# A change to a kernel

A Trainium2 kernel in raw Bass. Each change is traced through the code before it is run; then its result is given, and at the end why.

## The inputs

The reference program's inputs, by name, type and shape:

~~~text
x: float32 [100000, 128]
src: int32 [50000]
dst: int32 [50000]
edge_attr_64: float32 [50000, 64]
edge_type_64: int32 [50000]
edge_weight: float32 [50000]
L0_gnn_weight: float32 [128, 128]
L0_gnn_weight_edge: float32 [64, 128]
L0_gnn_bias: float32 [128]
L1_gnn_W: float32 [2, 128, 64]
L1_gnn_b: float32 [2, 64]
L1_gnn_fc: float32 [2, 64, 1]
L1_gnn_bf: float32 [2]
L1_gnn_a_src: float32 [2, 64]
L1_gnn_a_dst: float32 [2, 64]
L2_gnn_W_self: float32 [128, 128]
L2_gnn_b_self: float32 [128]
L2_gnn_W_msg: float32 [128, 128]
L2_gnn_b_msg: float32 [128]
L2_gnn_rel_emb: float32 [64, 128]
L2_gnn_gamma: float32 [128]
L2_gnn_beta: float32 [128]
L3_gnn_Wq: float32 [128, 128]
L3_gnn_bq: float32 [128]
L3_gnn_Wk: float32 [128, 128]
L3_gnn_bk: float32 [128]
L3_gnn_Wv: float32 [128, 128]
L3_gnn_bv: float32 [128]
L3_gnn_Wd: float32 [8, 1]
L3_gnn_bd: float32 [8]
L3_gnn_Wo: float32 [128, 128]
L3_gnn_bo: float32 [128]
~~~

## The kernel

This version passes the check below. Parts that the changes do not touch are left out, as marked.

~~~python
import numpy as np
from contextlib import ExitStack
import concourse.bass as bass
from concourse import mybir
F32 = mybir.dt.float32
I32 = mybir.dt.int32
BF16 = mybir.dt.bfloat16
ALU = mybir.AluOpType
ACT = mybir.ActivationFunctionType
AX = mybir.AxisListType
P = 128
N = 100000
E = 50000
C = 128
D = 64
HEADS = 8
HD = C // HEADS
U = 8
NB = -(-E // (P * U))
T = NB * U
EP = P * T
FULL = E // T
REST = E - FULL * T
SKIP = 1 << 20
BIG = 1e30
EPS = 1e-5
LO = 512
HI = 256
ALPHA = 0.2
FLAGS = 5
CONT, FIRST, RSQRT, RDEG, TYPE = range(FLAGS)
SLICE_PARTS, SLICES = 80, 50
assert NB == SLICES - 1
assert NB % 2 == 1 and FULL == P - 1
class Step:
    def __init__(self, k, par, slot=None):
        self.k, self.par, self.blk, self.slot = k, par, 2 * k + par, slot
    def ago(self, n):
        at = self.par - n
        return Step(self.k + at // 2, at % 2, None if self.slot is None else (self.slot - n) % 4)
    def within(self, blocks):
        return not isinstance(self.blk, int) or 0 <= self.blk < blocks
def sweep(eng, body, blocks=NB, lag=0):
    body(Step(0, 0))
    body(Step(0, 1))
    pairs_end = (blocks - 3) // 2
    with eng.Fori(1, pairs_end) as k:
        body(Step(k, 0))
        body(Step(k, 1))
    for blk in range(2 * pairs_end, blocks + lag):
        body(Step(blk // 2, blk % 2))
def sweep_by_4(eng, body, blocks, lag):
    for blk in range(4):
        body(Step(blk // 2, blk % 2, blk))
    with eng.Fori(1, blocks // 4 - 1) as k:
        for slot in range(4):
            body(Step(2 * k + slot // 2, slot % 2, slot))
    for blk in range(blocks // 4 * 4 - 4, blocks + lag):
        body(Step(blk // 2, blk % 2, blk % 4))
def wait(eng, sem, value):
    if not isinstance(value, int) or value > 0:
        eng.wait_ge(sem, value)
def settle(eng, sem):
    eng.sem_inc(sem, 1)
class Chain:
    def __init__(self, sem, per):
        self.sem, self.per = sem, per
    def at(self, step):
        self.base, self.n = step.blk * self.per, 0
    def base_of(self, step):
        return step.blk * self.per
    def done(self, instruction):
        instruction.then_inc(self.sem, 1)
        self.n += 1
        assert self.n <= self.per
        return self.base + self.n
    def end(self, step):
        return (step.blk + 1) * self.per
class Line:
    def __init__(self, eng, sem):
        self.eng, self.sem, self.n = eng, sem, 0
# ... lines 82 to 85 left out
def middle(vector, n):
    return vector.unsqueeze(1).to_broadcast([vector.shape[0], n, vector.shape[1]])
# ... lines 88 to 105 left out
class Phase:
    def __init__(self, K, name):
        self.K, self.name = K, name
# ... lines 109 to 120 left out
    def sem(self, name):
        self.sems.append(self.K.nc.alloc_semaphore(f"{self.name}_{name}"))
        return self.sems[-1]
    def block(self):
        return self.stack.enter_context(self.K.nc.Block())
def declare(K):
    K.X = dram(K, "node_states", (N + EP, C))
    K.HOP = dram(K, "hop1_rows", (N, D))
    K.AGG = dram(K, "relation_rows", (N, C))
# ... lines 130 to 187 left out
def setup_tables(K):
    nc, A = K.nc, K.A
    with Phase(K, "setup") as ph:
# ... lines 191 to 222 left out
        def _(pool):
            pool.memset(K.ones[:, :], 1.0).then_inc(consts, 1)
            pool.memset(K.eps[:, :], EPS).then_inc(consts, 1)
            pool.iota(K.iota64[:, :], pattern=[[1, D]], base=0, channel_multiplier=0,
                      allow_small_or_imprecise_dtypes=True).then_inc(consts, 1)
            pool.wait_ge(consts, 1)
            for target, compare, step in ((K.ident, ALU.is_equal, 1), (K.below, ALU.is_gt, 1),
                                          (K.above, ALU.is_gt, -1)):
                pool.affine_select(out=target[:, :], in_=K.ones[:, :], compare_op=compare, fill=0.0,
                                   base=0, pattern=[[step, P]], channel_multiplier=-step).then_inc(consts, 1)
# ... lines 233 to 238 left out
        def _(pe):
            pe.wait_ge(consts, 6)
            pe.wait_ge(weights_loaded, 16 * 11)
            for n, (source, rows, _) in enumerate(turns):
                wait(pe, copied, n)
                pe.transpose(pT[:, 0:rows], source[0:rows, :], K.ident[0:rows, 0:rows]).then_inc(pe_step, 1)
# ... lines 245 to 248 left out
        def _(dve):
            line = Line(dve, dve_step)
            for n, (_, rows, target) in enumerate(turns):
                dve.wait_ge(pe_step, n + 1)
                dve.tensor_copy(target, pT[:, 0:rows]).then_inc(copied, 1)
            for n, (_, _, target) in enumerate(products):
                dve.wait_ge(pe_step, len(turns) + n + 1)
                dve.tensor_copy(target[:, :], pT[0:D, 0:C]).then_inc(copied, 1)
# ... lines 257 to 259 left out
            for a, target in ((K.vec["L1_gnn_a_dst"], K.w1[:, 2 * D:2 * D + 2]),
                              (K.vec["L1_gnn_a_src"], K.w1r[:, :])):
                line(dve.tensor_tensor(prod[:, :], K.w1[:, 0:C], a[:, :], ALU.mult))
                line(dve.tensor_reduce(target, prod[:, :].rearrange("p (h d) -> p h d", h=2), AX.X, ALU.add))
            b1, fc, bf = K.vec["L1_gnn_b"], K.vec["L1_gnn_fc"], K.vec["L1_gnn_bf"]
            line(dve.tensor_tensor(t1[:, :], b1[:, :], fc[:, :], ALU.mult))
            line(dve.tensor_reduce(t3[:, :], t1[:, :].rearrange("p (h d) -> p h d", h=2), AX.X, ALU.add))
# ... lines 267 to 278 left out
def sort_by_dst(K):
    nc = K.nc
    with Phase(K, "check") as ph:
# ... lines 282 to 294 left out
        def _(dve):
# ... lines 296 to 298 left out
            dve.tensor_reduce(fall_count[:, :], falls[:, :], AX.X, ALU.add).then_inc(counted, 1)
# ... lines 300 to 305 left out
def load_payload(sp, payload, table):
    return sp.dma_start(payload[:, :, :].rearrange("p t c -> p (t c)"),
                        bass.AP(table.tensor, 0, [[T * 4, P], [1, (T + 2) * 4]]))
def gather_features(K):
    nc = K.nc
    with Phase(K, "features") as ph:
# ... lines 312 to 314 left out
        rows = ph.sb("rows", [P, 2, U, D])
        loaded, numbered, settled = ph.sem("loaded"), ph.sem("numbered"), ph.sem("settled")
        index_in, gathered, stored = ([ph.sem(f"{n}{i}") for i in range(2)] for n in ("index_in", "gathered", "stored"))
# ... lines 318 to 329 left out
        def _(pool):
            def step(b):
                wait(pool, index_in[b.par], 16 * (b.k + 1))
                wait(pool, stored[b.par], 16 * b.k)
                settle(pool, settled)
                gather_rows(pool, K.A["edge_attr_64"], index, b.par, rows, gathered)
            sweep(pool, step)
        @block.sync
        def _(sp):
            load_payload(sp, payload, K.BY_DST).then_inc(loaded, 16)
            sp.wait_ge(numbered, 1)
            def step(b):
# ... lines 342 to 344 left out
                sp.dma_start(K.EDGE.rearrange("(p t) d -> p t d", p=P)[:, bass.ds(b.blk * U, U), :],
                             rows[:, b.par, :, :]).then_inc(stored[b.par], 16)
            sweep(sp, step)
            for i in range(2):
                sp.wait_ge(stored[i], 16 * uses(NB, i))
def sort_edges(K, name, key, target):
# ... lines 351 to 355 left out
    with Phase(K, name) as ph:
        load = [ph.sb(f"load{n}", [P, T, 4], I32) for n in range(2)]
# ... lines 358 to 382 left out
        before = ph.ps("before", [P, LO])
# ... lines 384 to 393 left out
        def _(sp):
            if by_src:
                sp.wait_ge(pads_set, 2)
                with nc.allow_non_contiguous_dma(reason="four fields of an edge side by side"):
                    for n, name in enumerate(("src", "dst", "edge_type_64", "edge_weight")):
                        a = A[name].bitcast(I32) if name == "edge_weight" else A[name]
                        sp.dma_start(load[0][0:FULL, :, n:n + 1],
# ... lines 401 to 404 left out
                body = K.BY_DST[1:EP + 1, :].rearrange("(p t) c -> p (t c)", p=P)
                sp.dma_start(body, load[0][:, :, :].rearrange("p t c -> p (t c)")).then_inc(by_dst, 16)
# ... lines 407 to 409 left out
            else:
                sp.dma_start(load[0][:, :, :].rearrange("p t c -> p (t c)"),
                             target[1:EP + 1, :].rearrange("(p t) c -> p (t c)", p=P)).then_inc(loaded, 16)
# ... lines 413 to 419 left out
        def _(act):
# ... lines 421 to 426 left out
            X, FEATURES, HOP, AGG = flat(K.X[0:N, :]), flat(K.EDGE[0:E, :]), flat(K.HOP[:, :]), flat(K.AGG[:, :])
            spare = K.X[N:N + EP, :].rearrange("(p t) d -> p (t d)", p=P)
            def copies(blk):
                act.dma_start(cut(X, blk), cut(x, blk)).then_inc(tables_set, 16)
# ... lines 431 to 438 left out
            def fill_step(b):
                wait(act, passes[1]["places"], 2 * b.blk)
                fills(b.blk)
                act.dma_start(spare[:, bass.ds(b.blk * U * C, U * C)], zeros[:, 0:U * C]).then_inc(tables_set, 16)
# ... lines 443 to 450 left out
        def _(pool):
            if by_src:
                pool.memset(zeros[:, :], 0.0).then_inc(filled, 1)
                pool.tensor_copy(fill[:, :, :], middle(K.vec["L2_gnn_b_self"][:, :], 25)).then_inc(filled, 1)
                pool.memset(edge_row[:, :], -1).then_inc(pads_set, 1)
                pool.memset(load[0][:, :, :], 0).then_inc(consts, 1)
                pool.wait_ge(consts, 1)
                pool.memset(load[0][:, :, 0:2], N).then_inc(pads_set, 1)
            else:
                pool.wait_ge(loaded, 16)
                pool.iota(load[0][:, :, 3], pattern=[[1, T]], base=0, channel_multiplier=T).then_inc(consts, 1)
# ... lines 462 to 469 left out
            pool.affine_select(out=tri[:, :], in_=K.ones[:, :], compare_op=ALU.is_ge, fill=0.0,
                               base=0, pattern=[[1, P]], channel_multiplier=-1).then_inc(consts, 1)
# ... lines 472 to 484 left out
        def _(dve):
# ... lines 486 to 488 left out
            for n, (width, op, amount) in enumerate(((LO, ALU.bitwise_and, LO - 1),
                                                     (HI, ALU.logical_shift_right, 9))):
                sems, source = passes[n], load[n]
# ... lines 492 to 507 left out
                dve.wait_ge(sems["before"], 1)
                line(dve.tensor_copy(begins[:, 0:width], before[:, 0:width]))
                dve.sem_inc(sems["copied"], 1)
                dve.wait_ge(sems["before"], 2)
# ... lines 512 to 565 left out
        def _(pe):
            pe.wait_ge(consts, 8)
            for n, width in enumerate((LO, HI)):
# ... lines 569 to 582 left out
                    .then_inc(sems["before"], 1)
                pe.wait_ge(sems["copied"], 2)
                pe.matmul(before[:, 0:width], K.ones[:, :], counts[:, 0:width], start=True, stop=True)\
                    .then_inc(sems["before"], 1)
                pe.wait_ge(sems["begun"], 1)
                def sums(b):
                    for u in range(U):
                        wait(pe, sems["ranked"], b.blk * U + u - 3)
                        wait(pe, sems["hot"], b.blk * U + u + 1)
                        settle(pe, pe_settled)
                        bank = running[:, u % 4, 0:width]
                        mine = ident[:, bass.ds(b.blk * 2 + u // GROUP, 1)].to_broadcast([P, P])
                        pe.matmul(bank, mine, begins_hi[:, 0:width], start=True, stop=False)
                        pe.matmul(bank, mine, begins_lo[:, 0:width], start=False, stop=False)
                        for earlier in range(u // GROUP * GROUP, u):
                            pe.matmul(bank, ones[:, :], onehot[:, earlier, 0:width], start=False, stop=False)
                        pe.matmul(bank, tri[:, :], onehot[:, u, 0:width], start=False, stop=True)\
                            .then_inc(sems["summed"], 1)
                sweep(pe, sums)
def order_tables(K):
    nc = K.nc
    with Phase(K, "tables") as ph:
# ... lines 605 to 615 left out
        rows = ph.ps("rows", [P, 2, P])
# ... lines 617 to 638 left out
        def _(act):
            for n, (o, _, _, _) in enumerate(orders):
# ... lines 641 to 644 left out
                act.activation(deg[:, :], carry[:, :], ACT.Identity, bias=begun[:, :]).then_inc(act_step, 1)
# ... lines 646 to 682 left out
                line(dve.tensor_tensor(d["add"][:, :], t1[:, :], spare[:, :], ALU.add))
# ... lines 684 to 708 left out
        last = chain.done(dve.bn_stats(bn[:, u, :], x[:, u, :]))
# ... lines 710 to 712 left out
    last = chain.done(dve.tensor_tensor(small["m2"], bn[:, 0:n, 2], bn[:, 0:n, 5], ALU.add))
    dve.wait_ge(chain.sem, last)
    last = chain.done(dve.tensor_tensor(small["sq"], small["diff"], small["diff"], ALU.mult))
# ... lines 716 to 718 left out
    last = chain.done(dve.reciprocal(small["rstd"], small["std"]))
# ... lines 720 to 723 left out
def stage_index(sp, buffer, source, b, sem):
    sp.dma_start(buffer[:, b.par, :], source[:, bass.ds(b.blk * U, U)]).then_inc(sem[b.par], 16)
def gather_rows(pool, table, index, par, rows, sem):
    for u in range(U):
        pool.indirect_dma_start(rows[:, par, u, :], None, table,
                                bass.IndirectOffsetOnAxis(ap=index[:, par, u:u + 1], axis=0)).then_inc(sem[par], 16)
def scatter_rows(pool, table, index, par, rows, sem, accumulate=False):
    for u in range(U):
        at = bass.IndirectOffsetOnAxis(ap=index[:, par, u:u + 1], axis=0)
        put_rows(pool, table, at, rows[:, par, u, :], accumulate).then_inc(sem[par], 16)
def put_rows(pool, table, at, rows, accumulate):
    if accumulate:
        return pool.indirect_dma_start(table, at, rows, None, bounds_check=table.shape[0] - 1,
                                       oob_is_err=True, compute_op=ALU.add)
    return pool.indirect_dma_start(table, at, rows, None, bounds_check=table.shape[0] - 1, oob_is_err=False)
# ... lines 739 to 744 left out
def edge_sum_layer(K, name, relational):
    nc, A, d = K.nc, K.A, K.order["d"]
    W = C + D
    source = K.X[0:N, :] if relational else A["x"]
    w, we = (K.wmsg, K.wrel) if relational else (K.w0, K.w0e)
    bias = K.bias2 if relational else K.vec["L0_gnn_bias"]
    target, put, put_first = (K.AGG[:, :], d["put"], d["put_first"]) if relational else \
        (K.X[:, :], d["add"], d["add_first"])
    scale = RDEG if relational else RSQRT
    with Phase(K, name) as ph:
        index = ph.sb("index", [P, 2, U], I32)
        put_index = ph.sb("put_index", [P, 2, U], I32)
        rows = ph.sb("rows", [P, 2, U, C])
# ... lines 758 to 762 left out
        result = ph.sb("result", [P, 2, U, C])
        bn = ph.sb("bn", [P, U, 6])
        small = small_tiles(ph, "norm", U)
# ... lines 766 to 768 left out
        def pair(n):
            return [ph.sem(f"{n}{i}") for i in range(2)]
# ... lines 771 to 776 left out
        sums = Chain(state, 2 * U)
# ... lines 778 to 782 left out
        def _(sp):
# ... lines 784 to 788 left out
            def step(b):
                ahead = b.ago(-2)
                if not relational:
                    wait(sp, state, sums.end(b.ago(2)))
# ... lines 793 to 803 left out
        def _(pool):
# ... lines 805 to 823 left out
            put_rows(pool, target, at, result[:, 1, 0, :], not relational).then_inc(first_sem, 16)
            pool.wait_ge(first_sem, 16)
        @block.scalar
        def _(act):
            def step(b):
# ... lines 829 to 832 left out
                wait(act, state, sums.end(b.ago(2)))
# ... lines 834 to 849 left out
        def _(pe):
# ... lines 851 to 861 left out
            def step(b):
                wait(pe, state, sums.end(b))
# ... lines 864 to 884 left out
        def _(dve):
            dve.memset(states[:, 1, U - 1, :], 0.0).then_inc(cleared, 1)
            dve.memset(head[:, :], 0.0).then_inc(cleared, 1)
            def statistics(b):
                stats.at(b)
                wait(dve, gathered[b.par], 16 * U * (b.k + 1))
                if relational:
                    wait(dve, state, sums.end(b.ago(2)))
# ... lines 893 to 900 left out
            def load_flags(b):
                wait(dve, state, sums.end(b.ago(2)))
# ... lines 903 to 907 left out
            def running_sums(b):
# ... lines 909 to 916 left out
                for u in range(U):
                    before = states[:, b.par, u - 1, :] if u else states[:, 1 - b.par, U - 1, :]
                    message = messages[:, b.par, u, :]
                    wait(dve, state, sums.base + 2 * u - 1)
# ... lines 921 to 923 left out
                    wait(dve, state, sums.base + 2 * u)
# ... lines 925 to 948 left out
            dve.wait_ge(state, sums.per * NB)
# ... lines 950 to 960 left out
def attention_inputs(K):
    nc, d = K.nc, K.order["s"]
    with Phase(K, "att_in") as ph:
        sides = ("far", "near")
        index = {s: ph.sb(f"index_{s}", [P, 2, U], I32) for s in sides}
        rows = {s: ph.sb(f"rows_{s}", [P, 2, U, C]) for s in sides}
        hidden = {s: ph.sb(f"hidden_{s}", [P, 2, U, C]) for s in sides}
# ... lines 968 to 976 left out
        def pair(n):
            return [ph.sem(f"{n}{i}") for i in range(2)]
        index_in, gathered, stored = pair("index_in"), pair("gathered"), pair("stored")
# ... lines 980 to 987 left out
        def _(sp):
# ... lines 989 to 999 left out
            def store(b):
                wait(sp, out, outs.end(b))
                for i, table in enumerate((K.H0, K.H1)):
                    sp.dma_start(table.rearrange("(p t) d -> p t d", p=P)[:, bass.ds(b.blk * U, U), :],
                                 heads[:, b.par, i, :, :]).then_inc(stored[b.par], 16)
            sweep(sp, step, lag=1)
            for i in range(2):
                sp.wait_ge(stored[i], 32 * uses(NB, i))
# ... lines 1008 to 1061 left out
        def _(dve):
# ... lines 1063 to 1073 left out
            def results(b):
                outs.at(b)
                wait(dve, mixed, 2 * (b.blk + 1))
                wait(dve, stored[b.par], 32 * b.k)
# ... lines 1078 to 1097 left out
def attention_weights(K):
    nc, d = K.nc, K.order["s"]
    with Phase(K, "att_w") as ph:
# ... lines 1101 to 1108 left out
        rows = ph.ps("rows", [P, 2, P])
        sums_ps = ph.ps("sums", [P, 2])
# ... lines 1111 to 1116 left out
        def _(pe):
            for n, (_, op) in enumerate(rounds):
                pe.wait_ge(ends_ready, n + 1)
                if op == "max":
                    pe.matmul(rows[:, 0, :], K.ones[:, :], diag[:, 0, :], start=True, stop=True)
                    pe.matmul(rows[:, 1, :], K.ones[:, :], diag[:, 1, :], start=True, stop=True)\
# ... lines 1123 to 1133 left out
        def _(dve):
# ... lines 1135 to 1138 left out
            for target, source in ((cut, cont[:, :]), (back_cut, back[:, :]), (first_cut, first[:, :]),
                                   (last_cut, d["last_seg"][:, :]), (later_cut, d["to_later"][:, :]),
                                   (earlier_cut, d["from_earlier"][:, :])):
                line(dve.tensor_scalar(target[:, :], source, BIG, -BIG, ALU.mult, ALU.add))
# ... lines 1143 to 1152 left out
            def segment_total(values, op):
# ... lines 1154 to 1168 left out
                if op == "max":
                    for m, (mask, target, edge_cut) in enumerate(((earlier_cut, in1, first_cut),
                                                                  (later_cut, in2, last_cut))):
                        line(dve.tensor_tensor(t2[:, :], mask[:, :], rows[:, m, :], ALU.add))
                        line(dve.tensor_reduce(target[:, :], t2[:, :], AX.X, ALU.max))
                        line(dve.tensor_scalar(t1[:, :], edge_cut[:, :], target[:, :], None, ALU.add))
# ... lines 1175 to 1194 left out
def running(dve, chain, b, states, messages, flags, head):
    chain.at(b)
    for u in range(U):
        before = states[:, b.par, u - 1, :] if u else states[:, 1 - b.par, U - 1, :]
        message = messages[:, b.par, u, :]
        wait(dve, chain.sem, chain.base + 2 * u - 1)
        chain.done(dve.scalar_tensor_tensor(states[:, b.par, u, :], before, flags[:, b.par, u, CONT:CONT + 1],
                                            message, ALU.mult, ALU.add))
        wait(dve, chain.sem, chain.base + 2 * u)
        chain.done(dve.scalar_tensor_tensor(head[:, :], message, flags[:, b.par, u, FIRST:FIRST + 1],
                                            head[:, :], ALU.mult, ALU.add))
def attention_hop1(K):
    nc, d = K.nc, K.order["s"]
    with Phase(K, "hop1") as ph:
# ... lines 1209 to 1214 left out
        def pair(n):
            return [ph.sem(f"{n}{i}") for i in range(2)]
        put_in, rows_in, flags_in, sent = (pair(n) for n in ("put_in", "rows_in", "flags_in", "sent"))
# ... lines 1218 to 1220 left out
        weighed, sums = Chain(weigh, 1), Chain(state, 2 * U)
        block = ph.block()
        @block.sync
        def _(sp):
# ... lines 1225 to 1227 left out
            def step(b):
                wait(sp, state, sums.end(b.ago(2)))
                sp.dma_start(messages[:, b.par, :, :],
                             K.H1.rearrange("(p t) d -> p t d", p=P)[:, bass.ds(b.blk * U, U), :])\
                    .then_inc(rows_in[b.par], 16)
                sp.dma_start(flags[:, b.par, :, :], d["flags"][:, bass.ds(b.blk * U, U), :])\
                    .then_inc(flags_in[b.par], 16)
                if b.ago(1).within(NB):
                    put_stage(b.ago(1))
            sweep(sp, step)
            put_stage(Step(NB // 2, 0))
        @block.gpsimd
        def _(pool):
            def step(b):
                wait(pool, put_in[b.par], 16 * (b.k + 1))
                wait(pool, state, sums.end(b))
# ... lines 1244 to 1249 left out
            at = bass.IndirectOffsetOnAxis(ap=d["put_first"][:, 0:1], axis=0)
# ... lines 1251 to 1253 left out
        def _(pe):
            pe.wait_ge(state, sums.per * NB)
# ... lines 1256 to 1258 left out
        def _(dve):
            dve.memset(states[:, 1, U - 1, :], 0.0).then_inc(cleared, 1)
            dve.memset(head[:, :], 0.0).then_inc(cleared, 1)
            def step(b):
# ... lines 1263 to 1269 left out
                weighed.done(dve.tensor_tensor(m, m, inner(K.att[1][:, bass.ds(b.blk * U, U)], D), ALU.mult))
                wait(dve, weigh, weighed.end(b))
                running(dve, sums, b, states, messages, flags, head)
# ... lines 1273 to 1275 left out
            dve.wait_ge(state, sums.per * NB)
            dve.tensor_tensor(states[:, 1, 0, :], over_ps[:, :], head[:, :], ALU.add).then_inc(cleared, 1)
def attention_hop2(K):
    nc, d = K.nc, K.order["s"]
    b1, fc, bf = K.vec["L1_gnn_b"], K.vec["L1_gnn_fc"], K.vec["L1_gnn_bf"]
    with Phase(K, "hop2") as ph:
# ... lines 1282 to 1285 left out
        result = ph.sb("result", [P, 2, U, C])
# ... lines 1287 to 1293 left out
        def pair(n):
            return [ph.sem(f"{n}{i}") for i in range(2)]
        index_in, put_in, rows_in, flags_in, gathered, sent = (
            pair(n) for n in ("index_in", "put_in", "rows_in", "flags_in", "gathered", "sent"))
# ... lines 1298 to 1300 left out
        weighed, sums = Chain(weigh, 2), Chain(state, 2 * U)
# ... lines 1302 to 1305 left out
        def _(sp):
            stage_index(sp, index, d["far"], Step(0, 0), index_in)
            stage_index(sp, index, d["far"], Step(0, 1), index_in)
# ... lines 1309 to 1311 left out
            def step(b):
                wait(sp, state, sums.end(b.ago(2)))
                sp.dma_start(messages[:, b.par, :, 0:D],
                             K.H0.rearrange("(p t) d -> p t d", p=P)[:, bass.ds(b.blk * U, U), :])\
                    .then_inc(rows_in[b.par], 16)
                sp.dma_start(flags[:, b.par, :, :], d["flags"][:, bass.ds(b.blk * U, U), :])\
                    .then_inc(flags_in[b.par], 16)
                if b.ago(1).within(NB):
                    put_stage(b.ago(1))
                if b.ago(-2).within(NB):
# ... lines 1322 to 1324 left out
            put_stage(Step(NB // 2, 0))
        @block.gpsimd
        def _(pool):
            def gather(b):
                wait(pool, index_in[b.par], 16 * (b.k + 1))
                wait(pool, state, sums.end(b.ago(2)))
                settle(pool, settled)
                for u in range(U):
                    pool.indirect_dma_start(messages[:, b.par, u, D:C], None, K.HOP[:, :],
                                            bass.IndirectOffsetOnAxis(ap=index[:, b.par, u:u + 1], axis=0))\
                        .then_inc(gathered[b.par], 16)
            def step(b):
                if b.ago(-2).within(NB):
# ... lines 1338 to 1341 left out
                scatter_rows(pool, K.X[:, :], put_index, b.par, result, sent, accumulate=True)
            gather(Step(0, 0))
            gather(Step(0, 1))
# ... lines 1345 to 1348 left out
            at = bass.IndirectOffsetOnAxis(ap=d["add_first"][:, 0:1], axis=0)
            put_rows(pool, K.X[:, :], at, result[:, 1, 0, :], True).then_inc(last_sem, 16)
            pool.wait_ge(last_sem, 16)
        @block.tensor
        def _(pe):
            pe.wait_ge(state, sums.per * NB)
# ... lines 1355 to 1367 left out
        def _(dve):
            dve.memset(states[:, 1, U - 1, :], 0.0).then_inc(cleared, 1)
            dve.memset(head[:, :], 0.0).then_inc(cleared, 1)
            def message_sums(b):
# ... lines 1372 to 1378 left out
                for i in range(2):
                    m = messages[:, b.par, :, i * D:(i + 1) * D]
                    weighed.done(dve.tensor_tensor(m, m, inner(K.att[i][:, bass.ds(b.blk * U, U)], D), ALU.mult))
                wait(dve, weigh, weighed.end(b))
                running(dve, sums, b, states, messages, flags, head)
            def rows_out(step_done, sem, s, v, n, wait_gate):
# ... lines 1385 to 1387 left out
                last = step_done(dve.tensor_tensor(v, s, middle(b1[:, :], n), ALU.add))
                dve.wait_ge(sem, last)
                settle(dve, settled_dve)
                last = step_done(dve.copy_predicated(v, m, middle(b1[:, :], n)))
                dve.wait_ge(sem, last)
                last = step_done(dve.tensor_tensor(w, v, middle(fc[:, :], n), ALU.mult))
                dve.wait_ge(sem, last)
                last = step_done(dve.tensor_reduce(g.rearrange("p u h -> p (u h)"), halves(w), AX.X, ALU.add))
                dve.wait_ge(sem, last)
                step_done(dve.tensor_tensor(g, g, middle(bf[:, :], n), ALU.add))
# ... lines 1398 to 1402 left out
                last = step_done(dve.scalar_tensor_tensor(w, w, ALPHA, middle(K.c1[:, :], n),
# ... lines 1404 to 1406 left out
            def finish(b):
                posts.at(b)
                wait(dve, state, sums.end(b))
                wait(dve, sent[b.par], 16 * U * b.k)
                wait(dve, post, posts.base_of(b))
                rows_out(posts.done, post, states[:, b.par, :, :], result[:, b.par, :, :], U,
# ... lines 1413 to 1418 left out
            dve.wait_ge(sent[1], 16 * U * uses(NB, 1))
            dve.wait_ge(post, posts.per * NB)
            line = Chain(ends, 9)
            line.at(Step(0, 0))
            dve.tensor_tensor(states[:, 1, 0, :], over_ps[:, :], head[:, :], ALU.add).then_inc(cleared, 1)
            dve.wait_ge(cleared, 3)
            rows_out(line.done, ends, states[:, 1, 0:1, :], result[:, 1, 0:1, :], 1,
                     lambda: dve.wait_ge(gated, NB + 1))
NP = 125
R = 10
NODE_BLOCKS = N // (NP * R)
assert NODE_BLOCKS * NP * R == N
SPLIT = 112
def layer2_nodes(K):
    nc = K.nc
# ... lines 1434 to 1440 stand in the diff
        act_out = buf("act_out")
        offset = ph.sb("offset", [NP, C])
        half = ph.sb("half", [NP, R])
        bn = ph.sb("bn", [NP, 2, R, 6])
        small = [{k: ph.sb(f"n{i}_{k}", [NP, R])[:, :] for k in
                  ("diff", "sum", "m2", "sq", "q", "std", "rstd", "nmr")} for i in range(2)]
        turned_ps = ph.ps("turned_ps", [P, 3, 512])
        mixed_ps = ph.ps("mixed_ps", [P, 3, 512])
        def pair(n):
            return [ph.sem(f"{n}{i}") for i in range(2)]
        x_in, agg_in, stored = pair("x_in"), pair("agg_in"), pair("stored")
        added, based, gelu, normed1, normed2 = (ph.sem(n) for n in (
            "added", "based", "gelu", "normed1", "normed2"))
        turned, copied, mixed, ready, settled, joined, scaled1, scaled2 = (ph.sem(n) for n in (
            "turned", "copied", "mixed", "ready", "settled", "joined", "scaled1", "scaled2"))
        sums1, sums2 = (Chain(ph.sem(n), R + 5) for n in ("sums1", "sums2"))
        roots1, roots2 = (Chain(ph.sem(n), 2) for n in ("roots1", "roots2"))
        outs = Chain(ph.sem("out"), 2)
        block = ph.block()
        view = lambda t: t.rearrange("(p r) d -> p r d", p=NP)
        X, AGG, OUT = view(K.X[0:N, :]), view(K.AGG[:, :]), view(K.out)
        parts = (slice(0, SPLIT), slice(SPLIT, NP))
        banks = [(m, min(4, R - 4 * m)) for m in range(3)]
# ... lines 1464 to 1486 stand in the diff
        @block.gpsimd
        def _(pool):
            pool.memset(half[:, :], -0.5).then_inc(ready, 1)
            pool.tensor_tensor(offset[:, :], K.vec["L2_gnn_beta"][0:NP, :], K.vec["L3_gnn_bo"][0:NP, :], ALU.add)\
                .then_inc(ready, 1)
# ... lines 1492 to 1498 stand in the diff
                wait(pool, sums.sem, sums.end(b))
                wait(pool, normed, b.blk)
                settle(pool, settled)
                last = roots.done(pool.tensor_scalar(sm["std"], sm["q"], 1.0 / C, EPS, ALU.mult, ALU.add))
# ... lines 1503 to 1525 stand in the diff
                before, older = b.ago(1), b.ago(2)
                if b.within(NODE_BLOCKS):
# ... lines 1528 to 1534 stand in the diff
                    for m, n in banks:
                        last = act.activation(act_out[:, before.par, 4 * m:4 * m + n, :],
                                              mixed_ps[0:NP, m, 0:n * C].rearrange("p (u c) -> p u c", c=C), ACT.Gelu)
                    last.then_inc(gelu, 1)
                if b.within(NODE_BLOCKS):
                    wait(act, turned, b.blk + 1)
                    wait(act, mixed, b.blk)
                    for m, n in banks:
                        last = act.activation(turned_sb[:, m, 0:n * NP], turned_ps[:, m, 0:n * NP], ACT.Copy)
# ... lines 1544 to 1550 stand in the diff
            def step(b):
                wait(pe, normed1, b.blk + 1)
                wait(pe, copied, b.blk)
                for u in range(R):
                    last = pe.transpose(turned_ps[:, u // 4, u % 4 * NP:(u % 4 + 1) * NP],
                                        hidden[:, b.par, u, :], K.ident[0:NP, 0:NP])
                last.then_inc(turned, 1)
                wait(pe, gelu, b.blk)
                wait(pe, agg_in[b.par], 32 * (b.k + 1))
                for m, n in banks:
                    pe.matmul(mixed_ps[0:NP, m, 0:n * C], K.ident[0:NP, 0:NP],
                              agg[:, b.par, 4 * m:4 * m + n, :].rearrange("p u c -> p (u c)"), start=True, stop=False)
                wait(pe, copied, b.blk + 1)
                for u in range(R):
                    last = pe.matmul(mixed_ps[0:NP, u // 4, u % 4 * C:(u % 4 + 1) * C],
                                     turned_sb[:, u // 4, u % 4 * NP:(u % 4 + 1) * NP],
                                     K.wself[:, :], start=False, stop=u % 4 == 3 or u == R - 1)
                last.then_inc(mixed, 1)
            sweep_by_4(pe, step, NODE_BLOCKS, 0)
        @block.vector
        def _(dve):
            def sums(b, c, i, rows, scaled):
                c.at(b)
                wait(dve, scaled, b.blk)
                norm_sums(dve, c, rows, R, bn[:, i, :, :], small[i])
            def scales(b, roots, i, normed, scaled):
                wait(dve, roots.sem, roots.end(b))
                wait(dve, normed, b.blk)
                sm = small[i]
                dve.scalar_tensor_tensor(sm["nmr"], sm["sum"], -0.5, sm["rstd"], ALU.mult, ALU.mult)\
                    .then_inc(scaled, 1)
            def step(b):
# ... lines 1583 to 1589 stand in the diff
                    dve.tensor_tensor(a, a, hidden[:, older.par, :, :], ALU.add).then_inc(joined, 1)
                if b.within(NODE_BLOCKS):
                    scales(b, roots1, 0, normed1, scaled1)
                if older.within(NODE_BLOCKS):
                    wait(dve, joined, older.blk + 1)
                    sums(older, sums2, 1, a, scaled2)
                if oldest.within(NODE_BLOCKS):
                    results(oldest)
                if older.within(NODE_BLOCKS):
                    scales(older, roots2, 1, normed2, scaled2)
            def results(b):
                outs.at(b)
                wait(dve, normed2, b.blk + 1)
                wait(dve, stored[b.par], 32 * b.k)
                wait(dve, based, b.blk + 1)
                r = result[:, b.par, :, :]
                last = outs.done(dve.tensor_tensor(r, act_out[:, b.par, :, :],
                                                   middle(K.vec["L2_gnn_gamma"][0:NP, :], R), ALU.mult))
                wait(dve, outs.sem, last)
                outs.done(dve.tensor_tensor(r, r, base[:, b.slot, :, :], ALU.add))
            sweep_by_4(dve, step, NODE_BLOCKS, 3)
def scores(K):
    nc, d = K.nc, K.order["s"]
    with Phase(K, "scores") as ph:
        sides = ("near", "far")
        index = {s: ph.sb(f"index_{s}", [P, 2, U], I32) for s in sides}
        rows = {s: ph.sb(f"rows_{s}", [P, 2, U, C]) for s in sides}
        plain = {s: ph.sb(f"plain_{s}", [P, U, C]) for s in sides}
        hidden = {s: ph.sb(f"hidden_{s}", [P, U, C]) for s in sides}
# ... lines 1619 to 1627 left out
        def pair(n):
            return [ph.sem(f"{n}{i}") for i in range(2)]
        index_in, gathered, v_out, row_out = pair("index_in"), pair("gathered"), pair("v_out"), pair("row_out")
# ... lines 1631 to 1638 left out
        def _(sp):
# ... lines 1640 to 1642 left out
            index_blocks(Step(0, 0))
            index_blocks(Step(0, 1))
            at = lambda table, b: table.rearrange("(p t) d -> p t d", p=P)[:, bass.ds(b.blk * U, U), :]
            def step(b):
                if b.within(NB):
                    wait(sp, gathered[b.par], 2 * 16 * U * (b.k + 1))
                    sp.dma_start(at(K.ROW, b), rows["near"][:, b.par, :, :]).then_inc(row_out[b.par], 16)
                if b.ago(-2).within(NB):
                    index_blocks(b.ago(-2))
                if b.ago(1).within(NB):
# ... lines 1653 to 1660 left out
        def _(pool):
            def step(b):
# ... lines 1663 to 1666 left out
                for s in sides:
                    gather_rows(pool, K.out, index[s], b.par, rows[s], gathered)
            sweep(pool, step)
        @block.scalar
        def _(act):
            def step(b):
# ... lines 1673 to 1677 left out
                for n, s in enumerate(sides):
                    wait(act, stat, stats.base_of(b) + 2 * SUMS + 2 * (n + 1))
                    wait(act, turned, 2 * (b.blk - 1) + n + 1)
                    for u in range(U):
                        last = act.activation(hidden[s][:, u, :], plain[s][:, u, :], ACT.Relu,
# ... lines 1683 to 1694 left out
        def _(pe):
            def step(b):
                before = outs.base_of(b.ago(1))
                for n, s in enumerate(sides):
                    wait(pe, normed, 2 * b.blk + n + 1)
                    wait(pe, copied, 2 * b.blk + n)
                    for u in range(U):
                        last = pe.transpose(turned_ps[:, u // 4, u % 4 * C:(u % 4 + 1) * C],
                                            hidden[s][:, u, :], K.ident[:, :])
# ... lines 1704 to 1719 left out
        def _(dve):
            def statistics(b):
# ... lines 1722 to 1724 left out
                for s in sides:
                    last = stats.done(dve.tensor_tensor(plain[s][:, :, :], rows[s][:, b.par, :, :],
                                                        middle(K.vec["L3_gnn_bo"][:, :], U), ALU.subtract))
# ... lines 1728 to 1732 left out
            def products(b):
                outs.at(b)
                kv = kv_ps[:, :, :].rearrange("p m (g c) -> p (m g) c", g=2)
                bias = lambda n: middle(K.vec[n][:, :], U)
                wait(dve, mixed, 2 * b.blk + 1)
                wait(dve, out, outs.base)
# ... lines 1739 to 1746 left out
                outs.done(dve.tensor_tensor(K.mean_diff[:, bass.ds(b.blk * U, U)], row_sums[:, b.par, 1, :],
                                            row_sums[:, b.par, 0, :], ALU.subtract))
                wait(dve, out, outs.base + 2)
# ... lines 1750 to 1752 left out
                outs.done(dve.tensor_reduce(
                    K.score[:, bass.ds(b.blk * U, U), :].rearrange("p u h -> p (u h)"),
                    q_sb[:, :, :].rearrange("p u (h e) -> p (u h) e", e=HD), AX.X, ALU.add))
            def step(b):
                if b.within(NB):
                    statistics(b)
                if b.ago(1).within(NB):
                    products(b.ago(1))
            sweep(dve, step, lag=1)
def score_softmax(K):
    nc, d = K.nc, K.order["s"]
    with Phase(K, "softmax") as ph:
# ... lines 1765 to 1789 left out
        def _(dve):
# ... lines 1791 to 1795 left out
            line(dve.tensor_tensor(t1[:, :, :], inner(K.mean_diff[:, :], HEADS), middle(K.vec["L3_gnn_Wd"][:, :], T),
                                   ALU.mult))
            line(dve.tensor_tensor(sc, sc, t1[:, :, :], ALU.add))
            line(dve.tensor_tensor(sc, sc, middle(K.vec["L3_gnn_bd"][:, :], T), ALU.add))
            line(dve.tensor_scalar(cut[:, :], d["real"][:, :], BIG, -BIG, ALU.mult, ALU.add))
            line(dve.tensor_tensor(sc, sc, inner(cut[:, :], HEADS), ALU.add))
            dve.tensor_reduce(top[:, :], by_head(sc), AX.X, ALU.max).then_inc(ready, 1)
            dve.wait_ge(pe_step, 1)
            line(dve.tensor_reduce(top8[:, :], turned_ps[:, :], AX.X, ALU.max))
# ... lines 1805 to 1807 left out
            dve.tensor_tensor(sc, sc, middle(top[:, :], T), ALU.subtract).then_inc(ready, 1)
            dve.wait_ge(act_step, 1)
            dve.tensor_reduce(total[:, :], by_head(sc), AX.X, ALU.add).then_inc(ready, 1)
            dve.wait_ge(pe_step, 3)
            line(dve.reciprocal(total[:, :], sum_ps[:, :]))
            line(dve.tensor_tensor(sc, sc, middle(total[:, :], T), ALU.mult))
def layer3(K):
    nc, d = K.nc, K.order["s"]
    with Phase(K, "layer3") as ph:
# ... lines 1817 to 1821 left out
        result = ph.sb("result", [P, 2, U, C])
# ... lines 1823 to 1828 left out
        def pair(n):
            return [ph.sem(f"{n}{i}") for i in range(2)]
        put_in, rows_in, flags_in, own_in, sent = (pair(n) for n in ("put_in", "rows_in", "flags_in", "own_in", "sent"))
# ... lines 1832 to 1834 left out
        weighed, sums, posts = Chain(weigh, 1), Chain(state, 2 * U), Chain(post, 2)
        block = ph.block()
        @block.sync
        def _(sp):
            at = lambda table, b: table.rearrange("(p t) d -> p t d", p=P)[:, bass.ds(b.blk * U, U), :]
# ... lines 1840 to 1843 left out
            def step(b):
                wait(sp, state, sums.end(b.ago(2)))
                sp.dma_start(messages[:, b.par, :, :], at(K.V, b)).then_inc(rows_in[b.par], 16)
                sp.dma_start(flags[:, b.par, :, :], d["flags"][:, bass.ds(b.blk * U, U), :])\
# ... lines 1848 to 1850 left out
                if b.ago(1).within(NB):
                    put_stage(b.ago(1))
            sweep(sp, step)
            put_stage(Step(NB // 2, 0))
        @block.gpsimd
        def _(pool):
            def step(b):
# ... lines 1858 to 1860 left out
                scatter_rows(pool, K.out, put_index, b.par, result, sent)
# ... lines 1862 to 1865 left out
            at = bass.IndirectOffsetOnAxis(ap=d["put_first"][:, 0:1], axis=0)
            put_rows(pool, K.out, at, result[:, 1, 0, :], False).then_inc(last_sem, 16)
# ... lines 1868 to 1881 left out
        def _(pe):
            tile_at = lambda t, u: t[:, u // 4, u % 4 * C:(u % 4 + 1) * C]
            def step(b):
                wait(pe, state, sums.end(b))
# ... lines 1886 to 1904 left out
        def _(dve):
            dve.memset(states[:, 1, U - 1, :], 0.0).then_inc(cleared, 1)
            dve.memset(head[:, :], 0.0).then_inc(cleared, 1)
            def message_sums(b):
# ... lines 1909 to 1915 left out
                share = K.score[:, bass.ds(b.blk * U, U), :].rearrange("p u h -> p (u h)")
                weighed.done(dve.tensor_tensor(m, m, inner(share, HD), ALU.mult))
                wait(dve, weigh, weighed.end(b))
                running(dve, sums, b, states, messages, flags, head)
            def finish(b):
# ... lines 1921 to 1924 left out
                for m in range(2):
                    part = slice(4 * m, 4 * m + 4)
                    posts.done(dve.tensor_tensor(result[:, b.par, part, :],
# ... lines 1928 to 1938 left out
            dve.wait_ge(state, sums.per * NB)
            dve.tensor_tensor(states[:, 1, 0, :], over_ps[:, :], head[:, :], ALU.add).then_inc(cleared, 1)
            dve.wait_ge(mixed, NB + 1)
            dve.tensor_tensor(result[:, 1, 0, :], mixed_ps[:, 0, 0:C], own_first[:, :], ALU.add).then_inc(cleared, 1)
_OUT = ("out_0", (N, C))
def kernel(**inputs):
# ... lines 1945 to 1948 left out
    for name, value in inputs.items():
        a = np.ascontiguousarray(value)
        arrays[f"in_{name}"] = a
        A[name] = nc.dram_tensor(f"in_{name}", a.shape, mybir.dt.from_np(a.dtype), kind="ExternalInput").ap()
# ... lines 1953 to 1956 left out
~~~

## The check

Each version is built for the chip and then run in the instruction-level simulator with its race detector on. The run must end, and the outputs must be finite and agree with the reference within bounds. A version can fail by a data race, a semaphore race, a deadlock, NaN or inf, wrong values, a read of memory that it has not written, or a refusal by the build. The simulator fills memory that was never written with NaN and refuses most reads of bytes that still belong to an earlier tile.

## Change 1, to the kernel above

~~~diff
--- before.py
+++ after.py
@@ -1434,7 +1434,7 @@
     with Phase(K, "nodes") as ph:
         def buf(n, parities=2):
             return ph.sb(n, [NP, parities, R, C])
-        x, agg, result = buf("x"), buf("agg"), buf("result")
+        x, agg, result = buf("x", 4), buf("agg"), buf("result")
         base = buf("base", 4)
         hidden = buf("hidden")
         turned_sb = ph.sb("turned_sb", [P, 3, 512])
@@ -1464,23 +1464,26 @@
         @block.sync
         def _(sp):
             def step(b):
+                if b.ago(-1).within(NODE_BLOCKS):
+                    load_x(b.ago(-1))
                 if b.within(NODE_BLOCKS):
-                    load(b)
+                    load_agg(b)
                 if b.ago(4).within(NODE_BLOCKS):
                     store(b.ago(4))
-            def load(b):
-                rows = bass.ds(b.blk * R, R)
-                wait(sp, normed1, b.blk - 1)
-                wait(sp, based, b.blk - 1)
+            def load_x(b):
+                wait(sp, normed1, b.blk - 3)
+                wait(sp, based, b.blk - 3)
                 for p in parts:
-                    sp.dma_start(x[p, b.par, :, :], X[p, rows, :]).then_inc(x_in[b.par], 16)
+                    sp.dma_start(x[p, b.slot, :, :], X[p, bass.ds(b.blk * R, R), :]).then_inc(x_in[b.par], 16)
+            def load_agg(b):
                 wait(sp, mixed, b.blk - 1)
                 for p in parts:
-                    sp.dma_start(agg[p, b.par, :, :], AGG[p, rows, :]).then_inc(agg_in[b.par], 16)
+                    sp.dma_start(agg[p, b.par, :, :], AGG[p, bass.ds(b.blk * R, R), :]).then_inc(agg_in[b.par], 16)
             def store(b):
                 wait(sp, outs.sem, outs.end(b))
                 for p in parts:
                     sp.dma_start(OUT[p, bass.ds(b.blk * R, R), :], result[p, b.par, :, :]).then_inc(stored[b.par], 16)
+            load_x(Step(0, 0, 0))
             sweep_by_4(sp, step, NODE_BLOCKS, 4)
             for i in range(2):
                 sp.wait_ge(stored[i], 32 * uses(NODE_BLOCKS, i))
@@ -1492,7 +1495,7 @@
             pool.wait_ge(ready, 2)
             def x_stage(b):
                 wait(pool, x_in[b.par], 32 * (b.k + 1))
-                xb = x[:, b.par, :, :]
+                xb = x[:, b.slot, :, :]
                 pool.tensor_tensor(xb, xb, middle(K.x2_less_x[0:NP, :], R), ALU.add).then_inc(added, 1)
             def root(b, sums, roots, sm, normed):
                 roots.at(b)
@@ -1503,23 +1506,24 @@
                 wait(pool, roots.sem, last)
                 roots.done(pool.tensor_tensor(sm["rstd"], sm["std"], half[:, :], ALU.pow))
             def step(b):
-                after, older = b.ago(-1), b.ago(2)
+                after, older = b.ago(-2), b.ago(2)
                 if b.within(NODE_BLOCKS):
                     root(b, sums1, roots1, small[0], normed1)
                     wait(pool, outs.sem, outs.end(b.ago(4)))
-                    pool.tensor_tensor(base[:, b.slot, :, :], x[:, b.par, :, :], middle(offset[:, :], R), ALU.add)\
+                    pool.tensor_tensor(base[:, b.slot, :, :], x[:, b.slot, :, :], middle(offset[:, :], R), ALU.add)\
                         .then_inc(based, 1)
                 if older.within(NODE_BLOCKS):
                     root(older, sums2, roots2, small[1], normed2)
                 if after.within(NODE_BLOCKS):
                     x_stage(after)
-            x_stage(Step(0, 0))
+            x_stage(Step(0, 0, 0))
+            x_stage(Step(0, 1, 1))
             sweep_by_4(pool, step, NODE_BLOCKS, 2)
         @block.scalar
         def _(act):
-            def norm(b, i, source, target, func):
+            def norm(i, source, target, func):
                 for u in range(R):
-                    last = act.activation(target[:, b.par, u, :], source[:, b.par, u, :], func,
+                    last = act.activation(target[:, u, :], source[:, u, :], func,
                                           bias=small[i]["nmr"][:, u:u + 1], scale=small[i]["rstd"][:, u:u + 1])
                 return last
             def step(b):
@@ -1528,7 +1532,7 @@
                     wait(act, scaled1, b.blk + 1)
                     wait(act, joined, b.blk - 1)
                     wait(act, turned, b.blk - 1)
-                    norm(b, 0, x, hidden, ACT.Relu).then_inc(normed1, 1)
+                    norm(0, x[:, b.slot, :, :], hidden[:, b.par, :, :], ACT.Relu).then_inc(normed1, 1)
                 if before.within(NODE_BLOCKS):
                     wait(act, mixed, before.blk + 1)
                     wait(act, outs.sem, outs.base_of(before.ago(2)) + 1)
@@ -1544,7 +1548,7 @@
                     last.then_inc(copied, 1)
                 if older.within(NODE_BLOCKS):
                     wait(act, scaled2, older.blk + 1)
-                    norm(older, 1, act_out, act_out, ACT.Identity).then_inc(normed2, 1)
+                    norm(1, act_out[:, older.par, :, :], act_out[:, older.par, :, :], ACT.Identity).then_inc(normed2, 1)
             sweep_by_4(act, step, NODE_BLOCKS, 2)
         @block.tensor
         def _(pe):
@@ -1583,7 +1587,7 @@
                 older, oldest = b.ago(2), b.ago(3)
                 if b.within(NODE_BLOCKS):
                     wait(dve, added, b.blk + 1)
-                    sums(b, sums1, 0, x[:, b.par, :, :], scaled1)
+                    sums(b, sums1, 0, x[:, b.slot, :, :], scaled1)
                 if older.within(NODE_BLOCKS):
                     wait(dve, gelu, older.blk + 1)
                     a = act_out[:, older.par, :, :]
~~~

### Trace

**Step 1. Inventory of the diff.**
- Hunk 1: `x` grows from 2 to 4 slots of `[NP, R, C]`. `agg` and `result` keep 2.
- Hunk 2 (sync): `load` splits into `load_x` and `load_agg`. `load_x(b+1)` is issued in step b, with waits `normed1` and `based` at `b.blk - 3`, writing slot `b.slot` and incrementing `x_in[b.par]`. A prologue `load_x(Step(0, 0, 0))` is added.
- Hunk 3 (pool): `x_stage` addresses `b.slot`; its wait stays on `x_in[b.par]`.
- Hunk 4 (pool): `after` becomes `b.ago(-2)`, base reads `x[:, b.slot]`, and the prologue stages blocks 0 and 1.
- Hunks 4 to 6 (scalar): `norm` takes slices; x is read by slot, and hidden and act_out by parity.
- Hunk 7 (vector): `sums1` reads x by slot.

**Step 2. Space and shapes.** One slot is 10 * 128 * 4 = 5120 bytes, so x grows by 10240 bytes to 20480. The phase's printed buffers come to roughly 90 KB per partition. The persistent tables are partly left out, so the total cannot be formed, but the growth is small against about 208 KiB usable. The slice `x[:, b.slot, :, :]` is `[NP, R, C]`, and `target[:, u, :]` is `[NP, C]`, as before. Operands remain in SBUF on the same engines.

**Step 3. Slot arithmetic.** `ago(n)` gives slot `(slot - n) % 4`. `Step(0,0,0).ago(-1)` is k=0, par=1, slot=1. `Step(0,1,1).ago(-1)` has at=2, hence k=1, par=0, slot=2. In the loop, `Step(2*k + slot//2, slot%2, slot)` has blk 4k+slot, so slot equals blk mod 4. NODE_BLOCKS is 100000/1250 = 80. The loop k runs 1 to 18 (blocks 4 to 75), and the tail starts at 76. Sync at step 78 loads 79; at step 79, `ago(-1)` is 80 and is refused by `within`. Pool stages 79 at step 77. Every block is loaded and staged once.

**Step 4. Can slot reuse overwrite live data?** Block c reuses the slot of c-4. Readers of x(c-4) after Pool's `x_stage` are the vector sums, the scalar norm and the pool base. `wait(sp, normed1, c - 3)` covers the norm of c-4, which follows `scaled1`, and so follows the statistics and root of that block. `wait(sp, based, c - 3)` covers the base. For c=4 both values are 1, naming block 0. The bytes themselves are protected by these two waits.

**Step 5. Deadlock?** Pool's prologue needs only the loads of blocks 0 and 1. Sync issues load 0 in its prologue and load 1 at the start of step 0, with values -3 and -2, for which `wait` emits nothing. At step 4, `load_x(5)` needs `normed1` 2 and `based` 2. Blocks 0 and 1 reach those from x and agg loads already issued, and base 1 waits for no output, since `outs.end(b.ago(4))` is negative. At a middle step 40, `load_x(41)` needs 38, while blocks up to 40 are already loaded. Pool's base of 37 needs outputs of 33, whose vector step is 36. No cycle appears there.

**Step 6. Does the x_in count still name one block's data?** `x_stage` does `wait(pool, x_in[b.par], 32 * (b.k + 1))`, and each load makes two DMAs of +16. The trip by hand on sync:
- Prologue: load 0, two DMAs, final value of `x_in[0]` 32.
- Step 0: load 1 on `x_in[1]`; then `load_agg(0)` with `mixed` value -1, so no wait.
- Step 1: `load_x(2)`, with `normed1` value -1 and `based` value -1, so neither wait is emitted. It posts two more +16 on `x_in[0]`.

Nothing on sync stands between the load of block 0 and that of block 2. Four DMAs are therefore outstanding on `x_in[0]` while pool waits for 32 in `x_stage(Step(0, 0, 0))`. The same holds for blocks 1 and 3: `load_x(3)` has value 0, no wait, and `load_agg(1)` before it waits on `mixed` 0, also nothing.

**Step 7. Does queue order save it?** The Trainium skill's DMA page says completion is not FIFO per issuing engine, and that two DMAs in flight sharing one semaphore can let the earlier wait pass on the later DMA's engine increments. The split at `SPLIT = 112` makes 112-partition and 13-partition transfers, which use different numbers of engines. For HWDGE, the unused engines' share is posted immediately: the 13-partition DMA uses at most 13 engines, so at least 3 of its 16 arrive without any data. Value 32 can thus be met by parts of block 2 while part of block 0 is missing.

**Step 8. Does the steady state close it?** `load_x(c)` follows `based >= c-3`, block c-4's base. Pool's order in step c-4 is root, base, root(older), then `x_stage(c-2)`. The base of c-4 proves only that `x_stage(c-3)` was passed. The previous same-parity wait, in `x_stage(c-2)`, comes after it. Sync's `mixed` wait in step c-2 is for value c-3, again block c-4. For c=4: block 0 based, block 2's wait possibly still pending on `x_in[0]`, target 32*2 = 64, and load 4 adds toward 96. The hazard recurs at loads 4 and 5, before the first store's wait.

**Step 9. How did the old lines keep it apart?** The earlier `load(2)` waited `normed1` 1, which follows block 0's x_stage through `added`, statistics and norm. Only one load per parity was pending. That separation went with the change from `b.blk - 1` to `b.blk - 3`, while the semaphores remained two.

**Step 10. Remaining places.** `load_agg` keeps `wait(sp, mixed, b.blk - 1)`; block 2 waits for block 0's matmuls, so `agg_in` stays single. `hidden` and `act_out` parity indexing is unchanged. The scalar norm of x follows `scaled1`, hence `added`.

**Step 11. Weighing.** The slots are right and no cycle shows. The fault is in the semaphore count: on every schedule, the loads of blocks 0 and 2 reach `x_in[0]` with no order against pool's wait for 32. A possible consequence is pool touching x before its load lands, but the root and first-met form is a wait that different increments can satisfy. The forecast is a semaphore race on `x_in`.

Verdict before the run: it fails with a semaphore race (chance of passing: 5 in 100).

### Result

The version failed with a semaphore race.

~~~text
SemaphoreRace: Pool (I-15004) waits for semaphore $100 nodes_x_in0 >= 32, which can be met by SP (I-14737) (incremented it to 16), SP (I-14738) (incremented it to 32) and also by SP (I-14743) (incremented it to 48), SP (I-14744) (incremented it to 64): on hardware the wait may pass after either.
~~~

## Trying a fix

Step 6 found it. Pool I-15004 is the wait for 32 on `nodes_x_in0` in `x_stage(Step(0, 0, 0))`. SP I-14737 and I-14738 are block 0's loads, and I-14743 and I-14744 are block 2's. Each of the four slots needs its own semaphore and count.

~~~diff
--- before.py
+++ after.py
@@ -1449,5 +1449,6 @@
         def pair(n):
             return [ph.sem(f"{n}{i}") for i in range(2)]
-        x_in, agg_in, stored = pair("x_in"), pair("agg_in"), pair("stored")
+        x_in = [ph.sem(f"x_in{i}") for i in range(4)]
+        agg_in, stored = pair("agg_in"), pair("stored")
         added, based, gelu, normed1, normed2 = (ph.sem(n) for n in (
             "added", "based", "gelu", "normed1", "normed2"))
@@ -1475,5 +1476,5 @@
                 wait(sp, based, b.blk - 3)
                 for p in parts:
-                    sp.dma_start(x[p, b.slot, :, :], X[p, bass.ds(b.blk * R, R), :]).then_inc(x_in[b.par], 16)
+                    sp.dma_start(x[p, b.slot, :, :], X[p, bass.ds(b.blk * R, R), :]).then_inc(x_in[b.slot], 16)
             def load_agg(b):
                 wait(sp, mixed, b.blk - 1)
@@ -1495,5 +1496,5 @@
             pool.wait_ge(ready, 2)
             def x_stage(b):
-                wait(pool, x_in[b.par], 32 * (b.k + 1))
+                wait(pool, x_in[b.slot], 8 * (b.blk - b.slot) + 32)
                 xb = x[:, b.slot, :, :]
                 pool.tensor_tensor(xb, xb, middle(K.x2_less_x[0:NP, :], R), ALU.add).then_inc(added, 1)
~~~

Block c now shares a semaphore only with c-4. Its load waits for `based` at c-3, and Pool increments that after its `x_in` wait for c-4, so the later increments are ordered. `b.blk - b.slot` is four times the round, so the count grows by 32 per round: blocks 0 to 3 wait for 32, block 4 for 64. Two more semaphores are needed. The remaining risk is a second fault in left-out lines; the printed waits show no cycle. Chance of passing: 90 in 100.

The patched version passed the check.

The pass confirms that the race on `x_in` is gone and that two more semaphores fit. The patch cures the fault, adds no wait and gives up no prefetch; it was not run on a chip. "Block c now shares a semaphore only with c-4" is false: every fourth block shares it. "Each of the four slots needs its own semaphore" is too strong: with two semaphores, a wait in `load_x` for `added` at `b.blk - 1`, which follows the `x_in` wait of block c-2, would also order the increments.

## Why change 1 failed

The rule that decides, on the Trainium skill's DMA page, is that DMAs in flight on one semaphore can satisfy each other's waits. Before the change, load 2 waited for `normed1` at 1, which follows block 0's `x_stage`.

A chip can be harmed, though no chip run is shown: Pool could add to x before block 0 has landed, and the late data could overwrite the sum.

The trace in hindsight. The forecast was right, and steps 6 and 9 decided it. Step 6 finds no emitted wait between the loads of blocks 0 and 2, and step 9 names the order that was lost.

The patched version keeps the four slots, the waits at `b.blk - 3` and the prologue of two stages. Its pass therefore settles, in the simulator, the doubts on space, slot reuse and deadlock in steps 2, 4 and 5. Step 2 left the total open because the persistent tables are partly left out.

To carry over. When a prefetch is deepened by adding buffer slots and loosening its waits, check for each wait on a DMA semaphore that every increment it does not count is ordered after the wait, or after the increments it counts. The count must match the loads that share the semaphore: uses of the slot where each slot has one, uses of the parity where each parity has one.
